# A change to a kernel

A Trainium2 kernel in raw Bass. Each change is traced through the code before it is run; then its result is given, and at the end why.

## The inputs

The reference program's inputs, by name, type and shape:

~~~text
L0_attn_x: float32 [2, 2048, 256]
L0_attn_W_q: float32 [256, 256]
L0_attn_W_k: float32 [256, 256]
L0_attn_W_v: float32 [256, 256]
L0_attn_W_o: float32 [256, 256]
L0_ffn_w_router: float32 [256, 16]
L0_ffn_w_fc: float32 [16, 256, 128]
L0_ffn_w_gate: float32 [16, 256, 128]
L0_ffn_w_proj: float32 [16, 128, 256]
L0_c: float32 [2, 256]
L0_wmod: float32 [256, 1536]
L1_attn_Wq: float32 [256, 256]
L1_attn_Wk: float32 [256, 256]
L1_attn_Wv: float32 [256, 256]
L1_attn_Wo: float32 [256, 256]
L1_ffn_W_qkv: float32 [256, 768]
L1_ffn_b_qkv: float32 [768]
L1_ffn_W_gate: float32 [256, 8]
L1_ffn_b_gate: float32 [8]
L1_ffn_W_experts: float32 [8, 256, 256]
L1_ffn_b_experts: float32 [8, 256]
L1_c: float32 [2, 256]
L1_wmod: float32 [256, 1536]
~~~

## The kernel

This version passes the check below. Parts that the changes do not touch are left out, as marked.

~~~python
from collections import namedtuple
from contextlib import ExitStack
import numpy as np
import concourse.bass as bass
from concourse import mybir
ALU = mybir.AluOpType
ACT = mybir.ActivationFunctionType
AX = mybir.AxisListType
F32 = mybir.dt.float32
BF16 = mybir.dt.bfloat16
F32R = mybir.dt.float32r
I32 = mybir.dt.int32
U32 = mybir.dt.uint32
ds = bass.ds
P = 128
B, T, D = 2, 2048, 256
NH, HD = 16, 16
NT = B * T // P
TPB = T // P
G = 512
TPG = G // P
GPB = T // G
KH = D // P
HG = 4
NHG = NH // HG
AUG = HD + 1
VROW = HG * AUG
NPART = 2
NSHIFT = 2
SHIFT0 = 2 * HD
LOROWS = NSHIFT + HD
XROWS = SHIFT0 + LOROWS
# ... lines 33 to 38 stand in the diff
EPS_LN, EPS_LIN = 1e-5, 1e-6
HALF = D // 2
NHH = NH // KH
def named(**things):
    return namedtuple("Named", things)(**things)
def allocators(ctx, nc, tag):
    sems = []
    def semaphore(name):
        sems.append(nc.alloc_semaphore(f"{tag}_{name}"))
        return sems[-1]
    def clear():
        if sems:
            nc.clear_and_free_semaphores(sems)
            nc.all_engine_barrier()
    ctx.callback(clear)
    return (lambda name, shape, dt=F32: ctx.enter_context(nc.sbuf_tensor(f"{tag}_{name}", shape, dt)),
            lambda name, shape, dt=F32: ctx.enter_context(nc.psum_tensor(f"{tag}_{name}", shape, dt)),
            semaphore)
def settle(eng, m):
    eng.sem_inc(m.settled, 1)
def group_of(b, q):
    return b * GPB + q
def group_behind(b, q, by):
    n = (group_of(b, q) + by) % (B * GPB)
    return n // GPB, n * TPG
def next_group(b, q):
    return group_behind(b, q, 1)
def ln_buffers(ctx, nc, tag, ring=1):
    sb, pb, sem = allocators(ctx, nc, tag)
    return named(
        stats=sb("ln_stats", [P, TPG, 6]), mv=sb("ln_mv", [P, TPG, 2]), std=sb("ln_std", [P, TPG]),
        rstd=sb("ln_rstd", [P, TPG]), z=sb("ln_z", [P, TPG, D]), hT=sb("ln_hT", [P, ring * KH, G]),
        zT=pb("ln_zT", [P, KH, G]),
        stats_done=sem("ln_stats_done"), var_ready=sem("ln_var_ready"), std_ready=sem("ln_std_ready"),
        rstd_ready=sem("ln_rstd_ready"), z_ready=sem("ln_z_ready"), zT_ready=sem("ln_zT_ready"),
        h_ready=sem("ln_h_ready"))
def ln_stats(nc, dve, m, ln, n, tile):
    settle(dve, m)
    for t in range(TPG):
        nc.vector.bn_stats(ln.stats[:, t], m.x[:, ds(tile + t, 1)].rearrange("p a d -> p (a d)")).then_inc(ln.stats_done, 1)
    dve.wait_ge(ln.stats_done, n * TPG + TPG)
    settle(dve, m)
    for t in range(TPG):
# ... lines 82 to 101 left out
def ln_shift(nc, act, m, ln, n, b, layer, which, h_free=lambda: None, slot=0):
# ... lines 103 to 110 left out
    sb, pb, sem = allocators(ctx, nc, tag)
# ... lines 112 to 145 left out
def attention_inputs(ctx, nc, tag):
    sb, _, sem = allocators(ctx, nc, tag)
# ... lines 148 to 233 left out
        split_store(sync, io, sp, n, 1, q, paired=paired)
# ... lines 235 to 241 left out
def project_layer0(nc, m, io, ai):
    with ExitStack() as ctx:
        sb, pb, sem = allocators(ctx, nc, "qkv0")
# ... lines 245 to 277 left out
        def _(sync):
# ... lines 279 to 316 left out
        def _(pool):
# ... lines 318 to 349 left out
        def _(dve):
# ... lines 351 to 365 left out
            with dve.Fori(0, PAIRS_OF) as i:
                for slot in range(2):
                    n, b, q = place(i, slot)
                    _, tile = next_group(b, q)
# ... lines 370 to 398 left out
        def _(act):
# ... lines 400 to 414 left out
            with act.Fori(0, PAIRS_OF) as i:
                for slot in range(2):
                    n, b, q = place(i, slot)
                    b_next, _ = next_group(b, q)
# ... lines 419 to 434 left out
        def _(pe):
# ... lines 436 to 505 left out
def softmax_attention(nc, m, io, ai, tag, zero_slots=False, last=False):
    with ExitStack() as ctx:
        sb, pb, sem = allocators(ctx, nc, tag)
# ... lines 509 to 573 left out
        def _(sync):
# ... lines 575 to 614 left out
        def _(pool):
            set_shift_rows(nc, k_sb[1], ai)
            if zero_slots:
# ... lines 618 to 621 left out
                flat = io.slot_rows.rearrange("(p n) d -> p (n d)", p=P)
                for k in range(B * ROWS_B * D // P // ZEROS):
                    pool.dma_start(flat[:, k * ZEROS:(k + 1) * ZEROS], zeros[:]).then_inc(slots_zeroed, 16)
                pool.wait_ge(slots_zeroed, 16 * (B * ROWS_B * D // P // ZEROS))
            if last:
                pool.wait_ge(rows_set, 4)
                for i in range(B * GPB):
# ... lines 629 to 632 left out
                    for k in range(2):
                        for t in range(TPG):
                            pool.wait_ge(exp_done, (2 * (2 * TPG * i + k * TPG + t) + 4) * HG)
                            nc.gpsimd.indirect_dma_start(
                                out=got[:, k, t], out_offset=None, in_=io.tile_out,
                                in_offset=bass.IndirectOffsetOnAxis(ap=m.get_at[:, b, k, tile + t:tile + t + 1], axis=0),
                                bounds_check=B * ROWS_B - 1, oob_is_err=False).then_inc(got_in, 16)
# ... lines 640 to 662 left out
        def _(pe):
# ... lines 664 to 743 left out
        def _(act):
# ... lines 745 to 761 left out
        def _(dve):
# ... lines 763 to 812 left out
def wo_buffers(ctx, nc, tag, aT_ps, y_ps):
    sb, _, sem = allocators(ctx, nc, tag)
# ... lines 815 to 842 left out
def route_buffers(ctx, nc, tag, E):
    sb, pb, sem = allocators(ctx, nc, tag)
    return named(
# ... lines 846 to 848 left out
        logits_ready=sem("rt_logits_ready"), shifted=sem("rt_shifted"), exp_ready=sem("rt_exp_ready"), step=sem("rt_step"))
# ... lines 850 to 852 left out
def route_vector(nc, dve, m, rt, n, logits_ps, bias=None):
    E = rt.E
    done = [0]
    def step(ins):
        ins.then_inc(rt.step, 1)
        done[0] += 1
    def steps_done():
        dve.wait_ge(rt.step, n * ROUTE_STEPS + done[0])
    wide = lambda a: a.unsqueeze(2).broadcast_to([P, TPG, E])
    dve.wait_ge(rt.logits_ready, n + 1)
    if bias is None:
        step(nc.vector.tensor_copy(rt.p[:], logits_ps))
    else:
        step(nc.vector.tensor_tensor(rt.p[:], logits_ps, bias.unsqueeze(1).broadcast_to([P, TPG, E]), ALU.add))
    steps_done()
    step(nc.vector.reduce_max(rt.mx[:], rt.p[:], AX.X))
    steps_done()
    nc.vector.tensor_tensor(rt.logits[:], rt.p[:], wide(rt.mx[:]), ALU.subtract).then_inc(rt.shifted, 1)
    dve.wait_ge(rt.exp_ready, n + 1)
    step(nc.vector.reduce_sum(rt.tot[:], rt.e[:], AX.X))
    steps_done()
    step(nc.vector.reciprocal(rt.tot[:], rt.tot[:]))
    steps_done()
    step(nc.vector.tensor_tensor(rt.p[:], rt.e[:], wide(rt.tot[:]), ALU.mult))
    steps_done()
    settle(dve, m)
    for t in range(TPG):
        step(nc.vector.max(rt.top[:, t], rt.p[:, t]))
    steps_done()
    settle(dve, m)
    for t in range(TPG):
        step(nc.vector.max_index(rt.idx[:, t], rt.top[:, t], rt.p[:, t]))
    steps_done()
    step(nc.vector.tensor_copy(rt.idx_f[:], rt.idx[:, :, 0:2]))
    steps_done()
    for k in range(2):
        step(nc.vector.tensor_tensor(rt.hot[:, k], wide(rt.idx_f[:, :, k]),
                                     m.iota[:, 0:E].unsqueeze(1).broadcast_to([P, TPG, E]), ALU.is_equal))
    steps_done()
    assert done[0] == ROUTE_STEPS
def finish_layer0(nc, m, io):
    with ExitStack() as ctx:
        sb, pb, sem = allocators(ctx, nc, "post0")
        N, S = B * GPB, 2 * TPB
        w_gated, w_router = m.front_gated, m.front_router
        aT, hT = sb("aT", [P, KH, G]), sb("hT", [P, 2, KH, G])
        stats, mv = sb("stats", [P, 2, TPG, 6]), sb("mv", [P, N, TPG, 2])
        std, rstd = sb("std", [P, N, TPG]), sb("rstd", [P, N, TPG])
        aT_ps, y_ps, zT_ps = pb("aT_ps", [P, KH, G]), pb("y_ps", [P, TPG, D]), pb("zT_ps", [P, KH, G])
        logits_ps, counts_ps = pb("logits_ps", [P, 2, TPB, E0]), pb("counts_ps", [P, 2, TPB, E0])
        upto_ps = counts_ps[:].rearrange("p k t e -> p (k t) e")
        logits, lowered, exps = sb("logits", [P, B, TPB, E0]), sb("lowered", [P, B, TPB, E0]), sb("exps", [P, B, TPB, E0])
        tot, top_l, top_e = sb("tot", [P, TPB]), sb("top_l", [P, B, TPB, 2]), sb("top_e", [P, B, TPB, 2])
        top, idx, idx_f = sb("top", [P, B, TPB, 8]), sb("idx", [P, TPB, 8], U32), sb("idx_f", [P, TPB, 2])
        ones = sb("ones", [P, P], BF16)
        place = sb("place", [P, S, E0])
        pos, base, over, spot = sb("pos", [P, S]), sb("base", [P, S]), sb("over", [P, S]), sb("spot", [P, 2, S])
        put_at = sb("put_at", [P, B, 2, TPB], I32)
        ones_set = sem("ones_set")
        a_turned, aT_copied, y_ready, x_added = sem("a_turned"), sem("aT_copied"), sem("y_ready"), sem("x_added")
        stats_done, var_ready, std_ready, rstd_ready = sem("stats_done"), sem("var_ready"), sem("std_ready"), sem("rstd_ready")
        z_ready, zT_ready, h_ready, logits_ready = sem("z_ready"), sem("zT_ready"), sem("h_ready"), sem("logits_ready")
        logits_read, lowered_ready = sem("logits_read"), sem("lowered_ready")
        exp_ready, chosen_ready, counted, count_read = sem("exp_ready"), sem("chosen_ready"), sem("counted"), sem("count_read")
        step, put_ready, rows_put = sem("step"), sem("put_ready"), [sem(f"rows_put{b}") for b in range(B)]
        idx_zeroed = sem("idx_zeroed")
        ITEMS, RING, IT = B * E0, 4, CAP // P
        rows = sb("rows", [P, RING, IT, D])
        EH = E0 // 2
        w_gf, w_pr = sb("w_gf", [P, E0, KH, 2 * HID]), sb("w_pr", [P, E0, D])
        att = sb("att", [P, GPB, TPG, D])
        att_in, w_in = [sem(f"att_in{r}") for r in range(GPB)], sem("w_in")
        slot_hT = sb("slot_hT", [P, 2, KH, CAP])
        act_gate, hid = sb("act_gate", [P, 2, CAP]), sb("hid", [P, 2, CAP])
        y = sb("y", [P, RING, IT, D])
        rT_ps = y_ps[:].rearrange("p (r h) n -> p r h n", r=2)
        gf_ps = zT_ps[:].rearrange("p r (v n) -> p r v n", v=2)
        out_ps = aT_ps[:].rearrange("p r (t n) -> p r t n", t=IT)
        item_loaded, item_stored = [sem(f"item_loaded{r}") for r in range(RING)], [sem(f"item_stored{r}") for r in range(RING)]
        turned, shift_ready, gf_ready, silu_ready, hid_ready = sem("turned"), sem("shift_ready"), sem("gf_ready"), sem("silu_ready"), sem("hid_ready")
        out_ready, y_scaled = sem("out_ready"), sem("y_scaled")
        next_loaded, next_hi, next_lo, next_rows = sem("next_loaded"), sem("next_hi"), sem("next_lo"), [sem(f"next_rows{n}") for n in range(2)]
        first_added, first_var, first_std, first_rstd, first_z = sem("first_added"), sem("first_var"), sem("first_std"), sem("first_rstd"), sem("first_z")
        first_stats, first_mv, first_sd, first_rs = sb("first_stats", [P, TPG, 6]), sb("first_mv", [P, TPG, 2]), sb("first_sd", [P, TPG]), sb("first_rs", [P, TPG])
        tiles = lambda dram: dram[0:SLOTS].rearrange("(b e t p) d -> b e p t d", b=B, e=E0, p=P)
        tiles_of = lambda n: slice(n % GPB * TPG, (n % GPB + 1) * TPG)
        LATE = (GPB - 1) * TPG
        block = ctx.enter_context(nc.Block())
        @block.sync
        def _(sync):
            def load_rows(b, q):
                sync.dma_start(att[:, q], io.att_rows[b, q * G:(q + 1) * G].rearrange("(t p) d -> p t d", p=P)).then_inc(att_in[q], 16)
            for q in range(1, GPB):
                load_rows(0, q)
            load_rows(1, 0)
            gate_fc = io.w_gate_fc.rearrange("e p k n -> p e k n")
            weights = [(w_gf[:, 0:EH], gate_fc[:, 0:EH]), (w_gf[:, EH:E0], gate_fc[:, EH:E0]), (w_pr[:], io.w_proj.rearrange("e p n -> p e n"))]
            for q in range(GPB):
                if q < len(weights):
                    sync.dma_start(*weights[q]).then_inc(w_in, 16)
                if q > 0:
                    sync.wait_ge(a_turned, q + 1)
                    load_rows(1, q)
            def load(i):
                b, e, r = i // E0, i % E0, i % RING
                if e == 0:
                    sync.wait_ge(rows_put[b], 16 * 2 * TPB)
                sync.dma_start(rows[:, r], tiles(io.slot_rows)[b, e]).then_inc(item_loaded[r], 16)
            for i in range(RING):
                load(i)
            sync.dma_start(m.next_w_qk, io.l1_wqk).then_inc(next_loaded, 16)
            sync.dma_start(m.next_w_v, io.l1_wv).then_inc(next_loaded, 16)
            def store(i):
                sync.wait_ge(y_scaled, i + 1)
                sync.dma_start(tiles(io.slot_out)[i // E0, i % E0], y[:, i % RING]).then_inc(item_stored[i % RING], 16)
            for i in range(ITEMS + 2):
                if i + RING < ITEMS:
                    sync.wait_ge(turned, i + 1)
                    load(i + RING)
                if i >= 2:
                    store(i - 2)
            for r in range(RING):
                sync.wait_ge(item_stored[r], 16 * (ITEMS // RING))
            sync.wait_ge(next_loaded, 32)
# ... lines 977 to 984 stand in the diff
                        bounds_check=SLOTS - 1, oob_is_err=False).then_inc(rows_put[b], 16)
            for q in range(GPB - 1):
                pool.wait_ge(put_ready, 2 * q + 2)
                pool.wait_ge(z_ready, (q + 1) * TPG)
                put(0, q * TPG, (q + 1) * TPG)
            pool.wait_ge(put_ready, 2 * GPB)
            pool.wait_ge(z_ready, TPB)
            put(0, LATE, S)
            pool.wait_ge(put_ready, 2 * GPB + 2)
            pool.wait_ge(z_ready, NT)
            put(1, 0, S)
            for b in range(B):
                pool.wait_ge(rows_put[b], 16 * 2 * TPB)
            pool.wait_ge(next_loaded, 32)
            for kh in range(KH):
                nc.gpsimd.tensor_copy(m.next_wqk_hi[:, kh], m.next_w_qk[:, kh]).then_inc(next_hi, 1)
            for kh in range(KH):
                pool.wait_ge(next_hi, kh + 1)
                nc.gpsimd.tensor_tensor(m.next_wqk_lo[:, kh], m.next_w_qk[:, kh], m.next_wqk_hi[:, kh].bitcast(F32),
                                        ALU.subtract).then_inc(next_lo, 1)
            for r in range(RING):
                pool.wait_ge(item_stored[r], 16 * (E0 // RING))
            for n, got in enumerate((m.next_got, m.next_got2)):
                for t in range(TPG):
                    for k in range(2):
                        nc.gpsimd.indirect_dma_start(
                            out=got[:, t, k], out_offset=None, in_=io.slot_out[0:SLOTS // B],
                            in_offset=bass.IndirectOffsetOnAxis(ap=m.get_at[:, 0, k, n * TPG + t:n * TPG + t + 1], axis=0),
                            bounds_check=SLOTS // B - 1, oob_is_err=False).then_inc(next_rows[n], 16)
            pool.wait_ge(next_lo, KH)
            for n in range(2):
                pool.wait_ge(next_rows[n], 16 * 2 * TPG)
        @block.tensor
        def _(pe):
            def turn(n):
                rows_n = att[:, n % GPB] if n else m.front_att
                if n:
                    pe.wait_ge(att_in[n % GPB], 16 * (n // GPB + (n % GPB > 0)))
                pe.wait_ge(aT_copied, n * KH)
                for t in range(TPG):
                    for half in range(KH):
                        last = nc.tensor.transpose(aT_ps[:, half, t * P:(t + 1) * P], rows_n[:, t, half * P:(half + 1) * P], m.ident[:])
                last.then_inc(a_turned, 1)
            def project(n):
                pe.wait_ge(aT_copied, n * KH + KH)
                pe.wait_ge(x_added, n * 2)
                for t in range(TPG):
                    for kh in range(KH):
                        last = nc.tensor.matmul(y_ps[:, t], aT[:, kh, t * P:(t + 1) * P], w_gated[:, n // GPB, kh],
                                                start=(kh == 0), stop=(kh == KH - 1))
                    if t % 2:
                        last.then_inc(y_ready, 1)
            def turn_normed(n):
                pe.wait_ge(h_ready, n * KH)
                for t in range(TPG):
                    pe.wait_ge(z_ready, n * TPG + t + 1)
                    for half in range(KH):
                        last = nc.tensor.transpose(zT_ps[:, half, t * P:(t + 1) * P], m.z_all[:, n * TPG + t, half * P:(half + 1) * P], m.ident[:])
                last.then_inc(zT_ready, 1)
# ... lines 1044 to 1051 left out
            def count(b, s0, s1):
                hot = m.chosen[:, b].rearrange("p k t e -> p (k t) e")
                last = nc.tensor.matmul(upto_ps[:, s0:s1], m.triu_b[:], hot[:, s0:s1], start=True, stop=False, skip_group_check=True)
                for s in range(s1 - 1):
                    to = max(s + 1, s0)
                    last = nc.tensor.matmul(upto_ps[:, to:s1], ones[:], hot[:, s:s + 1].broadcast_to([P, s1 - to, E0]),
                                            start=False, stop=(s == s1 - 2), skip_group_check=True)
# ... lines 1059 to 1090 left out
            for s in range(N):
# ... lines 1092 to 1096 left out
                if s == GPB + 2:
                    pe.wait_ge(chosen_ready, 2 * GPB)
                    pe.wait_ge(count_read, GPB - 1)
                    count(0, LATE, S)
# ... lines 1101 to 1111 left out
            count(1, 0, S)
# ... lines 1113 to 1125 left out
        def _(act):
# ... lines 1127 to 1176 left out
        def _(dve):
            done = [0]
            def step_done(*instructions):
                for ins in instructions:
                    ins.then_inc(step, 1)
                    done[0] += 1
                dve.wait_ge(step, done[0])
# ... lines 1184 to 1196 left out
            def normalize(n):
# ... lines 1198 to 1200 left out
                for t in range(TPG):
                    nc.vector.tensor_scalar(m.z_all[:, n * TPG + t], m.x[:, n * TPG + t], mv[:, n, t, 0:1], rstd[:, n, t:t + 1],
# ... lines 1203 to 1227 left out
            def positions(i, b, s0, s1):
                at = slice(s0, s1)
# ... lines 1230 to 1236 left out
                step_done(nc.vector.tensor_scalar(over[:, at], pos[:, at], float(CAP), float(2 * SLOTS), ALU.is_gt, ALU.mult),
# ... lines 1238 to 1241 left out
                nc.vector.tensor_copy(put_at[:, b].rearrange("p k t -> p (k t)")[:, at], spot[:, 0, at]).then_inc(put_ready, 1)
                nc.vector.tensor_copy(m.get_at[:, b].rearrange("p k t -> p (k t)")[:, at], spot[:, 1, at]).then_inc(put_ready, 1)
                dve.wait_ge(put_ready, 2 * i + 2)
            nc.vector.memset(idx_f[:], 0.0).then_inc(idx_zeroed, 1)
            dve.wait_ge(idx_zeroed, 1)
            for n in range(N):
                if GPB <= n <= GPB + 2:
                    positions(n - GPB, 0, (n - GPB) * TPG, (n - GPB + 1) * TPG)
                if n == GPB + 1:
                    choose(GPB - 1)
                add(n)
                if n == GPB + 2:
                    positions(GPB - 1, 0, LATE, S)
                normalize(n)
                if n >= 2 and n != GPB + 1:
                    choose(n - 2)
            for n in (N - 2, N - 1):
                choose(n)
            positions(GPB, 1, 0, S)
            for b in range(B):
                lower(b)
            for b in range(B):
                shares(b)
            def hidden(i):
                dve.wait_ge(silu_ready, i + 1)
                if i >= 2:
                    dve.wait_ge(out_ready, i - 1)
                nc.vector.tensor_tensor(hid[:, i % 2], act_gate[:, i % 2], gf_ps[:, i % 2, 1], ALU.mult).then_inc(hid_ready, 1)
            def scale(i):
                b, r = i // E0, i % RING
                dve.wait_ge(out_ready, i + 1)
                if i >= RING:
                    dve.wait_ge(item_stored[r], 16 * (i // RING))
                gate = m.gates[:, 0, 1, b].unsqueeze(1).broadcast_to([P, IT, D])
                nc.vector.tensor_tensor(y[:, r], out_ps[:, i % 2], gate, ALU.mult).then_inc(y_scaled, 1)
            def add_first_rows(k):
                if k == 0:
                    dve.wait_ge(next_rows[0], 16 * 2 * TPG)
                for t in range(TPG):
                    if k:
                        dve.wait_ge(first_added, t + 1)
                    nc.vector.scalar_tensor_tensor(m.x[:, t], m.next_got[:, t, k], m.top_p[:, 0, k, t:t + 1], m.x[:, t],
                                                   ALU.mult, ALU.add).then_inc(first_added, 1)
            def first_statistics():
                dve.wait_ge(first_added, 2 * TPG)
                settle(dve, m)
                for t in range(TPG):
                    nc.vector.bn_stats(first_stats[:, t], m.x[:, t]).then_inc(first_var, 1)
                dve.wait_ge(first_var, TPG)
                settle(dve, m)
                for t in range(TPG):
                    nc.vector.bn_aggr(first_mv[:, t], first_stats[:, t]).then_inc(first_var, 1)
            def normalize_first():
                dve.wait_ge(rows_put[1], 16 * S)
                dve.wait_ge(first_std, 1)
                nc.vector.reciprocal(first_rs[:], first_sd[:]).then_inc(first_rstd, 1)
                dve.wait_ge(first_rstd, 1)
                for t in range(TPG):
                    nc.vector.tensor_scalar(m.next_z[:, t], m.x[:, t], first_mv[:, t, 0:1], first_rs[:, t:t + 1],
                                            ALU.subtract, ALU.mult).then_inc(first_z, 1)
                dve.wait_ge(first_z, TPG)
            hidden(0)
            for i in range(ITEMS):
                if i + 1 < ITEMS:
                    hidden(i + 1)
                scale(i)
                if i in (ITEMS - 5, ITEMS - 4):
                    add_first_rows(i - (ITEMS - 5))
                if i == ITEMS - 3:
                    first_statistics()
            normalize_first()
def linear_attention(nc, m, io):
    with ExitStack() as ctx:
        sb, pb, sem = allocators(ctx, nc, "lin")
        ln = ln_buffers(ctx, nc, "lin")
        HV = NHH * AUG
        HW = P // HG
        qk_ps = pb("qk_ps", [P, 4, G])
        kv_ps = pb("kv_ps", [P, 2 * D])
        o_ps = pb("o_ps", [P, NHG, P])
        st_ps = ln.zT[:, 0, 0:NH * AUG]
        turn_ps = ln.zT[:, 1].rearrange("p (g n) -> p g n", n=P)
        wo = wo_buffers(ctx, nc, "lin", qk_ps[:, 0:2], ln.zT[:].rearrange("p a n -> p (a n)").rearrange("p (t d) -> p t d", d=D))
        w_v, wqk_hi, wqk_lo = m.next_w_v, m.next_wqk_hi, m.next_wqk_lo
        h_hi, h_lo = sb("h_hi", [P, KH, G], F32R), sb("h_lo", [P, KH, G], F32R)
        h_hi_ready, h_lo_ready = sem("h_hi_ready"), sem("h_lo_ready")
        head_of, parity = sb("head_of", [P, NHH]), sb("parity", [P, 2])
        qkT = sb("qkT", [P, 4, G])
        q_one = sb("q_one", [P, 2, 2, G])
        masked = sb("masked", [P, 2, HG, 4, P])
        k_tok = sb("k_tok", [P, 2, D])
        va = sb("va", [P, 2, NH * AUG])
        kv_new = sb("kv_new", [P, 2, HV])
        kv_state = sb("kv_state", [P, 2, NHH, HW])
        o_sb = sb("o_sb", [P, NHG, P])
        den = sb("den", [P, NH])
        got = m.next_got
        rows_in = [sem(f"rows_in{t}") for t in range(TPG)]
        row_added = sem("row_added")
        loaded, ones_set = sem("loaded"), sem("ones_set")
# ... lines 1342 to 1352 left out
        def _(sync):
# ... lines 1354 to 1357 left out
        def _(pool):
# ... lines 1359 to 1363 left out
            for tile in range(2 * TPG, NT):
# ... lines 1365 to 1368 left out
                for k in range(2):
                    nc.gpsimd.indirect_dma_start(
                        out=got[:, t, k], out_offset=None, in_=io.slot_out,
                        in_offset=bass.IndirectOffsetOnAxis(ap=m.get_at[:, tile // TPB, k, tile % TPB:tile % TPB + 1], axis=0),
                        bounds_check=SLOTS - 1, oob_is_err=False).then_inc(rows_in[t], 16)
# ... lines 1374 to 1377 left out
        def _(pe):
# ... lines 1379 to 1498 left out
        def _(act):
# ... lines 1500 to 1521 left out
            def group(b, q, last_one=False):
                n = group_of(b, q)
                b_next, _ = next_group(b, q)
# ... lines 1525 to 1545 left out
        def _(dve):
# ... lines 1547 to 1572 left out
            def group(b, q, last_one=False, ahead=True):
                n = group_of(b, q)
                _, tile = next_group(b, q)
# ... lines 1576 to 1626 left out
            group(B - 1, GPB - 2, ahead=False)
            group(B - 1, GPB - 1, last_one=True, ahead=False)
            dve.wait_ge(wo.x_added, B * GPB * 2)
TILES, ITEM = 40, 2
ITEMS_B = TILES // ITEM
ROWS_B = TILES * P
STEPS_E = 2 * TPB
BROWS = 128
def project_layer1_ffn(nc, m, io, ai):
    with ExitStack() as ctx:
        sb, pb, sem = allocators(ctx, nc, "ffn1")
        N, S = B * GPB, 2 * TPB
        w_qkv, b_qk, b_v = sb("w_qkv", [P, KH, 3 * D]), sb("b_qk", [P, 4]), sb("b_v", [P, D])
        w_gate, b_gate = sb("w_gate", [P, KH, E1]), sb("b_gate", [P, E1])
        w_exp = sb("w_exp", [P, KH, E1 * D])
        bias, ones_r = sb("bias", [BROWS, E1 * D], F32R), sb("ones_r", [BROWS, P], F32R)
        stats, mv = sb("stats", [P, 2, TPG, 6]), sb("mv", [P, N, TPG, 2])
        std, rstd = sb("std", [P, N, TPG]), sb("rstd", [P, N, TPG])
        z_all = sb("z_all", [P, NT, D])
        b_raw = z_all[0:BROWS, NT - 2 * TPG:NT].rearrange("p t d -> p (t d)")
        bias_set, bias_loaded, bias_hi, bias_lo = sem("bias_set"), sem("bias_loaded"), sem("bias_hi"), sem("bias_lo")
        hT = sb("hT", [P, 2, KH, G])
        parts = sb("parts", [P, 2, 4, NPART, G], F32R)
        va = sb("va", [P, TPG, NH * AUG])
        zT_ps, qk_ps, v_ps = pb("zT_ps", [P, KH, G]), pb("qk_ps", [P, 4, G]), pb("v_ps", [P, TPG, D])
        logits_ps = zT_ps[:, 0, 0:TPG * E1].rearrange("p (t e) -> p t e", e=E1)
        stats_done, var_ready, std_ready, rstd_ready = sem("stats_done"), sem("var_ready"), sem("std_ready"), sem("rstd_ready")
        z_ready, zT_ready, h_ready = sem("z_ready"), sem("zT_ready"), sem("h_ready")
        loaded, exp_loaded, ones_set = sem("loaded"), sem("exp_loaded"), sem("ones_set")
        qk_ready, hi_ready, lo_ready = sem("qk_ready"), sem("hi_ready"), sem("lo_ready")
        stored = [sem(f"stored{r}") for r in range(2)]
        v_ready, v_copied, v_stored = sem("v_ready"), sem("v_copied"), sem("v_stored")
        logits, lowered, exps = sb("logits", [P, B, TPB, E1]), sb("lowered", [P, B, TPB, E1]), sb("exps", [P, B, TPB, E1])
        tot, top_l, top_e = sb("tot", [P, TPB]), sb("top_l", [P, B, TPB, 2]), sb("top_e", [P, B, TPB, 2])
        tiles_of = lambda n: slice(n % GPB * TPG, (n % GPB + 1) * TPG)
        top, idx, idx_f = sb("top", [P, B, TPB, 8]), sb("idx", [P, TPB, 8], U32), sb("idx_f", [P, TPB, 2])
        hot, ones = sb("hot", [P, B, S + 1, E1], BF16), sb("ones", [P, P], BF16)
        steps, tile_no, up_to = sb("steps", [P, STEPS_E]), sb("tile_no", [P, TILES]), sb("up_to", [P, E1, E1])
        over, cum, place = sb("over", [P, E1, STEPS_E]), sb("cum", [P, E1, E1]), sb("place", [P, S, E1])
        n_tiles, end, first = sb("n_tiles", [P, E1]), sb("end", [P, E1]), sb("first", [P, E1])
        spot = sb("spot", [P, S])
        past, which_f, which = sb("past", [1, TILES, E1 - 1]), sb("which_f", [1, TILES]), sb("which", [1, B, TILES], I32)
        counts_ps = [v_ps[:, 0:2].rearrange("p t d -> p (t d)"), zT_ps[:, 1]]
        upto_ps = [c[:, 0:(S + 1) * E1].rearrange("p (s e) -> p s e", e=E1) for c in counts_ps]
        logits_ready, logits_taken, lowered_ready, exp_ready = sem("logits_ready"), sem("logits_taken"), sem("lowered_ready"), sem("exp_ready")
        chosen_ready, counted, count_read, step = sem("chosen_ready"), sem("counted"), sem("count_read"), sem("step")
        put_ready, which_ready, rows_put = sem("put_ready"), sem("which_ready"), [sem(f"rows_put{b}") for b in range(B)]
        ITEMS, RING = B * ITEMS_B, 4
        spare = parts[:, 0].bitcast(F32).rearrange("p a r n -> p (a r n)")
        rows = spare[:, 0:RING * ITEM * D].rearrange("p (r t d) -> p r t d", r=RING, t=ITEM)
        y = spare[:, RING * ITEM * D:2 * RING * ITEM * D].rearrange("p (r t d) -> p r t d", r=RING, t=ITEM)
        slot_hT = hT[:, 0].rearrange("p h n -> p (h n)").rearrange("p (r h n) -> p r h n", r=2, h=KH)
        rT_ps = zT_ps[:].rearrange("p r (h n) -> p r h n", h=KH)
        out_ps = v_ps[:].rearrange("p (r t) d -> p r t d", t=ITEM)
        item_loaded, item_stored = [sem(f"item_loaded{r}") for r in range(RING)], [sem(f"item_stored{r}") for r in range(RING)]
        turned, shift_ready, out_ready, y_copied = sem("turned"), sem("shift_ready"), sem("out_ready"), sem("y_copied")
        by_item = lambda dram: dram.rearrange("(i t p) d -> i p t d", t=ITEM, p=P)
        MAX_FIRST = 7
        block = ctx.enter_context(nc.Block())
        @block.sync
        def _(sync):
            for dst, src in ((w_gate, io.w_gate1), (w_qkv, io.w_qkv), (b_gate, io.b_gate1), (b_qk, io.b_qk), (b_v, io.b_v),
                             (steps, io.steps), (tile_no, io.tile_no), (up_to, io.up_to)):
                sync.dma_start(dst[:], src).then_inc(loaded, 16)
            for row in (0, BROWS // 2):
                sync.dma_start(b_raw[row:row + 1], io.b_exp.rearrange("e (a d) -> a (e d)", a=1)).then_inc(bias_loaded, 16)
            def store_parts(n, b, q):
                for a in range(4):
                    sync.wait_ge(lo_ready, n * 4 + a + 1)
                    for part, (dram, row0) in enumerate((((io.q_hi, 0), (io.q_lo, NSHIFT)), ((io.k_hi, 0), (io.k_lo, 0)))[a // 2]):
                        dst = dram[ds(b, 1)].rearrange("a h c t -> (a h) c t")[a % 2 * NHH:(a % 2 + 1) * NHH, row0:row0 + HD, ds(q * G, G)]
                        sync.dma_start(dst, parts[:, n % 2, a, part].bitcast(F32)).then_inc(stored[n % 2], 16)
            for n in range(N):
                b, q = n // GPB, n % GPB
                store_parts(n, b, q)
                store_values(sync, io, va, v_copied, v_stored, n, b, q)
                if n == 0:
                    sync.dma_start(w_exp[:], io.w_exp).then_inc(exp_loaded, 16)
                if n == GPB:
                    for r in range(2):
                        sync.wait_ge(stored[r], GPB // 2 * 16 * 4 * NPART)
                    load_keys(sync, io, ai, ai.k[0], 0, 0)
                elif n > GPB:
                    load_queries(sync, io, ai, 0, n - GPB - 1)
            def load(i):
                if i % ITEMS_B == 0:
                    sync.wait_ge(rows_put[i // ITEMS_B], 16 * S)
                sync.dma_start(rows[:, i % RING], by_item(io.slot_rows)[i]).then_inc(item_loaded[i % RING], 16)
            for r in range(2):
                sync.wait_ge(stored[r], N // 2 * 16 * 4 * NPART)
            for i in range(RING):
                load(i)
            def store(i):
                sync.wait_ge(y_copied, i + 1)
                sync.dma_start(by_item(io.tile_out)[i], y[:, i % RING]).then_inc(item_stored[i % RING], 16)
            for i in range(ITEMS):
                if i == ITEMS_B + RING:
                    store_shift(sync, io, ai, 0, 0)
                if i + RING < ITEMS:
                    sync.wait_ge(turned, i + 1)
                    load(i + RING)
                if i > 0:
                    store(i - 1)
            store(ITEMS - 1)
            for r in range(RING):
                sync.wait_ge(item_stored[r], 16 * (ITEMS // RING))
            sync.wait_ge(v_stored, N * 16 * NHG)
        @block.gpsimd
        def _(pool):
            nc.gpsimd.memset(va[:].rearrange("p t (h c) -> p (t h) c", c=AUG)[:, :, HD:AUG], 1.0).then_inc(ones_set, 1)
            nc.gpsimd.memset(ones[:], 1.0).then_inc(ones_set, 1)
            nc.gpsimd.memset(hot[:, :, S], 0.0).then_inc(ones_set, 1)
            pool.wait_ge(ones_set, 3)
            pool.wait_ge(z_ready, TPG)
            set_shift_rows(nc, ai.k[0], ai)
            pool.wait_ge(ai.rows_set, 2)
            nc.gpsimd.memset(bias[:].bitcast(F32), 0.0).then_inc(bias_set, 1)
            nc.gpsimd.memset(ones_r[:].bitcast(F32), 1.0).then_inc(bias_set, 1)
            for b in range(B):
                pool.wait_ge(put_ready, b + 1)
# ... lines 1747 to 1752 stand in the diff
                            bounds_check=B * ROWS_B - 1, oob_is_err=False).then_inc(rows_put[b], 16)
            for b in range(B):
                pool.wait_ge(rows_put[b], 16 * S)
        @block.tensor
        def _(pe):
            def turn_normed(n):
                if n > 0:
                    pe.wait_ge(h_ready, n * KH)
                    pe.wait_ge(logits_taken, n)
                for t in range(TPG):
                    pe.wait_ge(z_ready, n * TPG + t + 1)
                    for half in range(KH):
                        last = nc.tensor.transpose(zT_ps[:, half, t * P:(t + 1) * P], z_all[:, n * TPG + t, half * P:(half + 1) * P], m.ident[:])
                last.then_inc(zT_ready, 1)
            def gate(n):
                pe.wait_ge(h_ready, n * KH + KH)
                for t in range(TPG):
                    for kh in range(KH):
                        last = nc.tensor.matmul(logits_ps[:, t], hT[:, n % 2, kh, t * P:(t + 1) * P], w_gate[:, kh],
                                                start=(kh == 0), stop=(kh == KH - 1))
                last.then_inc(logits_ready, 1)
            def queries_keys(n):
                for a in range(4):
                    if n > 0:
                        pe.wait_ge(lo_ready, (n - 1) * 4 + a + 1)
                    for kh in range(KH):
                        last = nc.tensor.matmul(qk_ps[:, a], w_qkv[:, kh, a * P:(a + 1) * P], hT[:, n % 2, kh],
                                                start=(kh == 0), stop=(kh == KH - 1))
                    last.then_inc(qk_ready, 1)
            def project_values(n):
                if n > 0:
                    pe.wait_ge(v_copied, n * 2)
                for pair in value_pairs(n):
                    if n == GPB and pair == 0:
                        pe.wait_ge(count_read, 1)
                    for t in (2 * pair, 2 * pair + 1):
                        for kh in range(KH):
                            last = nc.tensor.matmul(v_ps[:, t], hT[:, n % 2, kh, t * P:(t + 1) * P], w_qkv[:, kh, 2 * D:3 * D],
                                                    start=(kh == 0), stop=(kh == KH - 1))
                    last.then_inc(v_ready, 1)
            def count(b):
                pe.wait_ge(chosen_ready, (b + 1) * 2 * GPB)
                if b == 0:
                    pe.wait_ge(v_copied, GPB * 2)
                else:
                    pe.wait_ge(h_ready, N * KH)
                out, hots = upto_ps[b], hot[:, b]
                nc.tensor.matmul(counts_ps[b][:, 0:(S + 1) * E1], m.triu_b[:], hots.rearrange("p s e -> p (s e)"), start=True, stop=False, skip_group_check=True)
                for s in range(S):
                    last = nc.tensor.matmul(out[:, s + 1:S + 1], ones[:], hots[:, s:s + 1].broadcast_to([P, S - s, E1]),
                                            start=False, stop=(s == S - 1), skip_group_check=True)
# ... lines 1804 to 1816 left out
            def product(i):
                b = i // ITEMS_B
                if i % ITEMS_B == 0:
                    pe.wait_ge(which_ready, b + 1)
# ... lines 1821 to 1825 left out
                c = i % ITEMS_B * ITEM
# ... lines 1827 to 1836 left out
            def item(i):
                if i == 0:
                    turn_item(0)
                if i + 1 < ITEMS and (i + 1) % ITEMS_B:
                    turn_item(i + 1)
                product(i)
            def beside(k):
                if k == 1:
                    count(1)
                if k >= MAX_FIRST and (k - MAX_FIRST) % 2 == 0 and (k - MAX_FIRST) // 2 < ITEMS_B:
# ... lines 1847 to 1860 left out
            turn_item(ITEMS_B)
            for i in range(ITEMS_B, ITEMS):
                item(i)
        @block.scalar
        def _(act):
# ... lines 1866 to 1884 left out
            def shift_item(i):
                b = i // ITEMS_B
# ... lines 1887 to 1919 left out
            for i in range(ITEMS):
                if i + 1 < ITEMS and (i + 1) % ITEMS_B:
                    shift_item(i + 1)
                copy_item(i)
                if i + 1 < ITEMS and (i + 1) % ITEMS_B == 0:
                    shift_item(i + 1)
        @block.vector
        def _(dve):
            done = [0]
            def step_done(*instructions):
                for ins in instructions:
                    ins.then_inc(step, 1)
                    done[0] += 1
                dve.wait_ge(step, done[0])
# ... lines 1934 to 1941 left out
            def normalize(n):
# ... lines 1943 to 1945 left out
                for t in range(TPG):
                    nc.vector.tensor_scalar(z_all[:, n * TPG + t], m.x[:, n * TPG + t], mv[:, n, t, 0:1], rstd[:, n, t:t + 1],
# ... lines 1948 to 1974 left out
            def positions(b):
                upto, hots = upto_ps[b], hot[:, b, 0:S]
                dve.wait_ge(counted, b + 1)
                step_done(nc.vector.tensor_tensor(over[:], upto[:, S].unsqueeze(2).broadcast_to([P, E1, STEPS_E]),
# ... lines 1979 to 1983 left out
                step_done(nc.vector.tensor_scalar(first[:], first[:], float(P), float(b * ROWS_B - 1), ALU.mult, ALU.add))
                nc.vector.tensor_tensor(place[:], upto[:, 0:S], first[:].unsqueeze(1).broadcast_to([P, S, E1]), ALU.add).then_inc(count_read, 1)
# ... lines 1986 to 1988 left out
                nc.vector.tensor_copy(m.get_at[:, b].rearrange("p k t -> p (k t)"), spot[:]).then_inc(put_ready, 1)
            def experts_of_tiles(b):
# ... lines 1991 to 1993 left out
                nc.vector.tensor_copy(which[:, b], which_f[:]).then_inc(which_ready, 1)
# ... lines 1995 to 1998 left out
            def take_values(n):
                dve.wait_ge(v_stored, n * (16 * NHG)) if n > 0 else None
                for i, pair in enumerate(value_pairs(n)):
                    dve.wait_ge(v_ready, n * 2 + i + 1)
                    for t in (2 * pair, 2 * pair + 1):
                        ins = nc.vector.tensor_tensor(va[:, t].rearrange("p (h c) -> p h c", c=AUG)[:, :, 0:HD],
# ... lines 2005 to 2048 left out
def declare_state(nc, ctx):
    sb, _, sem = allocators(ctx, nc, "all")
# ... lines 2051 to 2059 left out
    m.get_at = sb("get_at", [P, B, 2, TPB], I32)
    m.chosen = sb("chosen", [P, B, 2, TPB, E0], BF16)
    return m
def carry_over(m):
    free = m.z_all[:, 0:TPB].rearrange("p t d -> p (t d)")
# ... lines 2065 to 2067 left out
    m.next_z = m.z_all[:, TPB + 2 * TPG:TPB + 3 * TPG]
    m.next_got2 = m.z_all[:, TPB:TPB + 2 * TPG].rearrange("p (t k) d -> p t k d", k=2)
def build_program(nc, tensors, out):
    dram = lambda name, shape, dt=F32: nc.dram_tensor(name, shape, dt).ap()
    io = named(out=out, **tensors,
# ... lines 2073 to 2077 left out
               slot_rows=dram("slot_rows", [B * ROWS_B, D]), slot_out=dram("slot_out", [SLOTS, D]),
               tile_out=dram("tile_out", [B * ROWS_B, D]))
    with ExitStack() as ctx:
        m = declare_state(nc, ctx)
        with ExitStack() as front:
            sb, _, _ = allocators(front, nc, "front")
# ... lines 2084 to 2089 left out
            with ExitStack() as both:
                sb, _, _ = allocators(both, nc, "next")
                m.z_all, m.next_wqk_hi, m.next_wqk_lo = sb("z_all", [P, NT, D]), sb("wqk_hi", [P, KH, 2 * D], F32R), sb("wqk_lo", [P, KH, 2 * D], F32R)
# ... lines 2093 to 2101 left out
def host_layout(inputs):
# ... lines 2103 to 2109 left out
    out = {
        "x": f("L0_attn_x").reshape(B * T, D),
        "c_t": np.stack([f("L0_c").T.reshape(KH, P, B), f("L1_c").T.reshape(KH, P, B)]).transpose(2, 0, 1, 3),
        "wmod": np.stack([halves(f("L0_wmod")), halves(f("L1_wmod"))], axis=1),
# ... lines 2114 to 2117 left out
        "w_gate_fc": np.concatenate([f("L0_ffn_w_gate").reshape(E0, KH, P, HID), f("L0_ffn_w_fc").reshape(E0, KH, P, HID)],
                                    axis=3).transpose(0, 2, 1, 3),
# ... lines 2120 to 2152 left out
~~~

## The check

Each version is built for the chip and then run in the instruction-level simulator with its race detector on. The run must end, and the outputs must be finite and agree with the reference within bounds. A version can fail by a data race, a semaphore race, a deadlock, NaN or inf, wrong values, a read of memory that it has not written, or a refusal by the build. The simulator fills memory that was never written with NaN and refuses most reads of bytes that still belong to an earlier tile. The race detector takes semaphore waits and drains, with what follows from them, as order. Queue order serves between TensorE's matmuls and transposes, except in the row-tile case below; on another engine it does not order a compute instruction's write after an earlier compute instruction's read, whatever the distance. It also counts as data races, when nothing orders them, two engines on one PSUM bank and 32-partition quadrant, reads included; two matmuls from different row tiles of one tiling mode into one bank and quadrant; and two Pool instructions in which different Q7 cores both read or both write the same 16 partitions, the cores being counted from each operand's start partition. A wait on an engine's compute instruction covers its earlier compute instructions. Most reads of SBUF or PSUM bytes last written under another tensor's name are refused, padding included.

## Change 1, to the kernel above

~~~diff
--- before.py
+++ after.py
@@ -33,6 +33,7 @@
 HROWS = 64
 PAIRS = 2
 E0, CAP = 16, 256
+FLIGHT = 3
 SLOTS = E0 * B * CAP
 E1 = 8
 HID = 128
@@ -977,8 +978,12 @@
         @block.gpsimd
         def _(pool):
             nc.gpsimd.memset(ones[:], 1.0).then_inc(ones_set, 1)
+            put_out = [0] * B
             def put(b, s0, s1):
                 for k, t in [divmod(s, TPB) for s in range(s0, s1)]:
+                    if put_out[b] >= FLIGHT:
+                        pool.wait_ge(rows_put[b], 16 * (put_out[b] - FLIGHT + 1))
+                    put_out[b] += 1
                     nc.gpsimd.indirect_dma_start(
                         out=io.slot_rows, out_offset=bass.IndirectOffsetOnAxis(ap=put_at[:, b, k, t:t + 1], axis=0),
                         in_=m.z_all[:, b * TPB + t], in_offset=None,
@@ -1747,6 +1752,8 @@
                 pool.wait_ge(z_ready, (b + 1) * TPB)
                 for k in range(2):
                     for t in range(TPB):
+                        if k * TPB + t >= FLIGHT:
+                            pool.wait_ge(rows_put[b], 16 * (k * TPB + t - FLIGHT + 1))
                         nc.gpsimd.indirect_dma_start(
                             out=io.slot_rows, out_offset=bass.IndirectOffsetOnAxis(ap=m.get_at[:, b, k, t:t + 1], axis=0),
                             in_=z_all[:, b * TPB + t], in_offset=None,
~~~

### Trace

1. Hunks in order.
 - Hunk 1 adds the constant `FLIGHT = 3`; no buffer.
 - Hunk 2, in `finish_layer0` on the Pool queue, adds a Python counter `put_out = [0] * B`. Before each scatter from put number 3 on, it adds `pool.wait_ge(rows_put[b], 16 * (put_out[b] - FLIGHT + 1))`. It touches semaphores `rows_put[0]` and `rows_put[1]`; the scatter's operands are unchanged.
 - Hunk 3 does the same in `project_layer1_ffn`, with `k * TPB + t` as the count, on that function's own `rows_put[b]`.

2. Hunk 1: is the name legal and is it used as a count? It is a Python integer defined at module level before both uses, and no printed line rebinds it. It only shapes wait values.

3. Hunk 2, loop by hand. TPB = 2048 / 128 = 16, S = 32, LATE = 3 * 4 = 12.
 - `put(0, 0, 4)`: scatters 0, 1 and 2 go out with no wait. At scatter 3, `put_out[0]` is 3, so the wait is `rows_put[0] >= 16`.
 - `put(0, 4, 8)`: the first wait has put_out 4 and asks for 32.
 - `put(0, 12, 32)`: the last scatter has put_out 31 and asks for 16 * 29 = 464.
 - `put(1, 0, 32)` counts on its own entry, from 16 up to 464.

4. Can a wait ask for more than will come? Before scatter j, j scatters have been issued and will give 16 * j in all. The wait asks for 16 * (j - 2), which is below that. Every awaited increment belongs to a DMA already issued, and no scatter depends on a later Pool instruction. `put_ready` and `z_ready` are waited on before each call and do not depend on `rows_put[0]` reaching an intermediate value. The throttle can therefore always be met, and a hang is excluded here.

5. Do the totals elsewhere still hold? `sync.wait_ge(rows_put[b], 16 * 2 * TPB)` asks for 512, and 32 scatters still give 512. `dve.wait_ge(rows_put[1], 16 * S)` also asks for 512. Each of these is met only when every DMA of that b has finished, so only one set of increments can meet it.

6. Which increments can meet the new wait for 16? At that point scatters 0, 1 and 2 are all in flight, each ending in `.then_inc(rows_put[b], 16)` on the same semaphore. Nothing before the wait orders their completions: the printed Pool lines between them contain no wait, and the three write rows of `io.slot_rows` as separate indirect DMAs. Being issued on one Pool queue does not settle it. The Trainium skill's page "DMA: Bandwidth & Descriptors" says that a DMA runs on up to 16 engines which finish independently, and that nothing orders DMAs across them. It gives this very case: with two DMAs in flight on one semaphore, a wait for an intermediate multiple of 16 can pass on the later DMA's increments, so each in-flight slot should have its own semaphore.

7. Following it: value 16 can come from scatter 0, from scatter 1 or 2 finishing first, or from a mix of their engines. For a middle trip, put_out 16, the wait is 224 = 14 * 16. The previous wait, 208, shows only that 13 scatters' worth of increments arrived, not which ones, so the ambiguity persists. The final trip's 464 out of a possible 496 is equally ambiguous. The wait guards no data, since `m.z_all` and `put_at` are not overwritten on its account. The check, however, counts a wait that different increments can meet as a fault whatever the data.

8. Does the printed kernel order such cases elsewhere? Its `item_loaded[r]`, `item_stored[r]` and `rows_in[t]` are split per ring slot, and `next_loaded` is awaited at its full 32. No printed line gives the three scatters separate semaphores, so nothing closes the question of step 6.

9. Hunk 3: `k * TPB + t` runs 0 to 31, the first wait is `rows_put[b] >= 16` at t = 3, and the last asks for 464. Three scatters share `rows_put[b]` again, so the same ambiguity holds. Totals of `16 * S` = 512 are unaffected, and a hang is excluded by the same counting. The function's semaphores are allocated under tag `ffn1` after layer 0's phases have cleared theirs on exit with `nc.clear_and_free_semaphores`, so no count is left over from layer 0.

10. Data side: the scatters' sources, destinations and bounds are unchanged, and the added waits only delay issue. No new operand, SBUF space or PSUM access appears, so values, NaN, unwritten reads and build rules gain no new risk.

11. Weighing: the one fault is the intermediate wait on a semaphore shared by three unordered DMAs. It is met first in `finish_layer0` at scatter 3 of b = 0, and the ambiguity is present on every schedule. The remaining doubt is whether the detector treats one Pool queue's DMAs as completing in order, which the Trainium skill denies. The forecast is a semaphore race.

Verdict before the run: it fails with a semaphore race (chance of passing: 10 in 100).

### Result

The version failed with a semaphore race.

~~~text
SemaphoreRace: Pool (I-21083) waits for semaphore $122 post0_rows_put0 >= 16, which can be met by Pool (I-21074) (incremented it to 16) and also by Pool (I-21080) (incremented it to 48): on hardware the wait may pass after either.
~~~

## Trying a fix

Step 6 found it: $122 is `rows_put[0]`, the wait for 16 stands before scatter 3, and I-21074 and I-21080 are its scatters 0 (to 16) and 2 (to 48). Waiting for everything issued, at every third scatter, keeps three in flight; `ffn1` has the same slip.

~~~diff
--- before.py
+++ after.py
@@ -982,6 +982,6 @@
             def put(b, s0, s1):
                 for k, t in [divmod(s, TPB) for s in range(s0, s1)]:
-                    if put_out[b] >= FLIGHT:
-                        pool.wait_ge(rows_put[b], 16 * (put_out[b] - FLIGHT + 1))
+                    if put_out[b] and put_out[b] % FLIGHT == 0:
+                        pool.wait_ge(rows_put[b], 16 * put_out[b])
                     put_out[b] += 1
                     nc.gpsimd.indirect_dma_start(
@@ -1753,6 +1753,6 @@
                 for k in range(2):
                     for t in range(TPB):
-                        if k * TPB + t >= FLIGHT:
-                            pool.wait_ge(rows_put[b], 16 * (k * TPB + t - FLIGHT + 1))
+                        if k * TPB + t and (k * TPB + t) % FLIGHT == 0:
+                            pool.wait_ge(rows_put[b], 16 * (k * TPB + t))
                         nc.gpsimd.indirect_dma_start(
                             out=io.slot_rows, out_offset=bass.IndirectOffsetOnAxis(ap=m.get_at[:, b, k, t:t + 1], axis=0),
~~~

The waits become 48, 96, up to 480, each the sum of all scatters issued so far, so every one must land. Later scatters are issued after the wait, and their increments are ordered behind it. The totals of 512 stand, no semaphore is added, and no wait asks for an unissued DMA, so a hang is excluded. The remaining risk is a fault that this one hid, of which the printed lines show none. Chance of passing: 94 in 100.

The patched version passed the check.

The run confirms the forecast: the shared-count race is gone and no second fault showed, though the patched version was not run on a chip. The patch cures the fault, since each new wait asks for all that was issued on its semaphore. It gives up the sliding window: every third scatter waits for all three before it, not the oldest alone. The cap of three also holds only for each `b`: scatters 30 and 31 of `b` 0 may still be in flight when those of `b` 1 start. The `ffn1` hunk was not tested alone, so its need is not proven by a run.

## Why change 1 failed

The rule that decides is in the message and on the Trainium skill's page "DMA: Bandwidth & Descriptors": DMAs finish independently across 16 engines, so an intermediate count shared by several in flight does not say which landed.

Before the change the scatters already shared `rows_put[b]`. The printed waits on it asked for 512, all 32 scatters, which only the full set can meet.

The early pass is real on a chip by that page, but the wait guards no data: it only throttles, and the 512 waits still cover every scatter. By the code the outputs would not be harmed (not run).

The trace in hindsight. The forecast was right, and step 6 decided it. The recount holds: 16 at put 3, 32 at put 4, 224 = 14 * 16 at put 16, 464 = 16 * 29 at put 31, and 496 = 31 * 16 possible there. Step 5's 512 is the full total.

The result settles the doubt left in step 11: the detector does not take one Pool queue's DMAs as completing in order. The same fault in `project_layer1_ffn`, named in step 9, was not reported in the failing run. The patched version has it in neither place: its waits there are also for every scatter issued so far on that semaphore.

To carry over. When a change adds a wait for part of the count on a DMA semaphore, or another DMA that increments it, look for the increments that the wait does not count. They are safe when they are ordered after the wait, or after the increments that it counts. Otherwise the wait can pass on them, so either wait for everything issued so far or give each in-flight slot its own semaphore.
